# Self-attention, cross-attention, GEGLU and feed-forward blocks over grouped rows

A Trainium2 kernel in raw Bass, and a series of changes to it. Each change is traced through the code, then its result is given.

The kernel runs five phases (`SELF`, `CROSS`, `GEGLU`, `CROSS2`, `FFN`) over eight groups of 256 rows, and each engine has its own program for a group. TensorE (PE) fills three rotating PSUM banks, `stage[n % 3]`, and raises `full`. ScalarE and VectorE copy the banks out and raise `act` and `dve`. `Counts` replays the work in Python and gives the semaphore value that each wait needs, with a separate running total for each semaphore name. Within a group the attention phases score against `kt`, take the softmax in `pr`, turn it through `scp` into `pt`, and multiply by the values in `zt` (`vb` in `CROSS2`), while keys and normalised rows of the next groups are prepared.

## The inputs

The reference program's inputs, by name, type and shape:

~~~text
x: float32 [32, 64, 128]
ctx_768: float32 [32, 64, 96]
L0_xattn_Wq1: float32 [128, 1024]
L0_xattn_Wk1: float32 [128, 1024]
L0_xattn_Wv1: float32 [128, 1024]
L0_xattn_Wo1: float32 [1024, 128]
L0_xattn_bo1: float32 [128]
L0_xattn_Wq2: float32 [128, 1024]
L0_xattn_Wk2: float32 [96, 1024]
L0_xattn_Wv2: float32 [96, 1024]
L0_xattn_Wo2: float32 [1024, 128]
L0_xattn_bo2: float32 [128]
L0_xattn_Wp: float32 [128, 1024]
L0_xattn_bp: float32 [1024]
L0_xattn_Wf: float32 [512, 128]
L0_xattn_bf: float32 [128]
L0_xattn_g1: float32 [128]
L0_xattn_b1: float32 [128]
L0_xattn_g2: float32 [128]
L0_xattn_b2: float32 [128]
L0_xattn_g3: float32 [128]
L0_xattn_b3: float32 [128]
L1_xattn_Wq: float32 [128, 128]
L1_xattn_bq: float32 [128]
L1_xattn_Wk: float32 [96, 128]
L1_xattn_bk: float32 [128]
L1_xattn_Wv: float32 [96, 128]
L1_xattn_bv: float32 [128]
L1_xattn_Wo: float32 [128, 128]
L1_xattn_bo: float32 [128]
L1_xattn_ln_g: float32 [128]
L1_xattn_ln_b: float32 [128]
L1_xattn_W1: float32 [128, 512]
L1_xattn_b1: float32 [512]
L1_xattn_W2: float32 [512, 128]
L1_xattn_b2: float32 [128]
~~~

## The kernel

This version passes the check below. Parts that the changes do not touch are left out, as marked.

~~~python
import concourse.bass as bass
from concourse import mybir
from contextlib import ExitStack
F32 = mybir.dt.float32
F32R = mybir.dt.float32r
ACT = mybir.ActivationFunctionType
ALU = mybir.AluOpType
AX = mybir.AxisListType
B, N, D, C = 32, 64, 128, 96
H, DH = 16, 64
H1 = D // H
FF = 4 * D
EPS = 1e-5
ROWS = 128
TILES = B * N // ROWS
T = 2
GB = T * ROWS // N
GR = T * ROWS
GROUPS = TILES // T
PAIRS = H // 2
BANK = 512
SELF, CROSS, GEGLU, CROSS2, FFN = range(5)
PHASES = 5
WITH_CTX = (CROSS, CROSS2)
K_BY_DVE = (3, 4)
Z_BY_ACT = (0, 1, 2)
def copiers(kind, i):
    if kind in ("fa", "fb"):
        return 1, 1
    if kind == "wt":
        return (1, 0) if i % 2 == 0 else (0, 1)
    if kind == "k":
        return (0, 1) if i in K_BY_DVE else (1, 0)
    if kind == "z":
        return (2, 0) if i in Z_BY_ACT else (1, 1)
    if kind in ("x", "qk", "at", "up1"):
        return 1, 0
    return 0, 1
# ... lines 39 to 42 left out
    def ahead(self, k):
        if self.first + k < GROUPS:
            return Step(self.phase, self.first + k, self.turn, self.turns)
        assert self.turn is None
        return Step(self.phase + 1, self.first + k - GROUPS) if self.phase + 1 < PHASES else None
    def before(self):
        return Step(self.phase, self.first - 1, self.turn, self.turns) if self.first > 0 else None
    def at(self, scale, offset=0):
        if self.turn is None:
            return self.first * scale + offset
        return self.turn * (2 * scale) + (self.first * scale + offset)
class Counts:
    def __init__(self):
# ... lines 56 to 61 left out
        for p in range(PHASES):
            for g in range(GROUPS):
                self.group(p, g)
    def tick(self, name, key, n=1):
        self.total[name] = self.total.get(name, 0) + n
        self.value[(name, *key)] = self.total[name]
    def use(self, kind, p, g, i=0):
        self.tick("full", (kind, p, g, i))
        for name, n in zip(("act", "dve"), copiers("up1" if kind == "up" and p == FFN else kind, i)):
            self.tick(name, (kind, p, g, i), n)
        self.uses.append((kind, p, g, i))
    def fold(self, p):
        for kind, n in (("wt", 6), ("fa", 4), ("fb", 4)):
            for i in range(n):
                self.use(kind, p, 0, i)
    def x(self, p, g):
        if p != CROSS2:
            for name in ("stats", "mean", "rstd", "biased"):
                self.tick(name, (p, g))
            if p == FFN:
                self.tick("summed2", (p, g))
        self.tick("normed", (p, g))
        if p != CROSS2:
            self.tick("high", (p, g))
            self.tick("rest", (p, g))
        if p in WITH_CTX:
            self.tick(f"ctx{g % 2}", (p, g), 16)
            self.tick("ctx_turned", (p, g))
        self.use("x", p, g)
    def p(self, p, g):
        for kind, n in {SELF: [("k", 8)], CROSS: [("k", 8)], CROSS2: [("qk", 1), ("v", 1)]}.get(p, [("up", 4)]):
            for i in range(n):
                self.use(kind, p, g, i)
                if kind == "up" and p == GEGLU:
                    self.tick("gelu", (p, g, i))
        if p == CROSS2:
            for t in range(T):
                self.tick("masked", (p, g, t))
    def group(self, p, g):
        self.start[("act", p, g)] = self.total["act"]
        self.start[("dve", p, g)] = self.total["dve"]
        self.start[("uses", p, g)] = len(self.uses)
        one, two = Step(p, g).ahead(1), Step(p, g).ahead(2)
        if p in (SELF, CROSS):
            for t in range(T):
                self.softmax(p, g, t)
            if one.phase != GEGLU:
                self.p(one.phase, one.first)
            for i in range(8):
                self.use("z", p, g, i)
            if one.phase == GEGLU:
                self.p(one.phase, one.first)
            for t in range(T):
                self.turned(p, g, t)
            self.x(two.phase, two.first)
            self.tick("out0", (p, g))
            self.use("out1", p, g)
        elif p == CROSS2:
            if one.phase == CROSS2:
                self.p(one.phase, one.first)
            self.softmax(p, g, 1)
            if g > 0:
                self.finish(p, g - 1)
            self.turned(p, g, 0)
            if one.phase == CROSS2:
                self.x(two.phase, two.first)
            self.tick("out0", (p, g))
            self.turned(p, g, 1)
# ... lines 130 to 146 left out
    def softmax(self, p, g, t):
        for name in ("scores", "max", "shifted", "exp"):
            self.tick(name, (p, g, t))
        if p != CROSS2:
            for name in ("sums", "recip", "probs"):
                self.tick(name, (p, g, t))
    def turned(self, p, g, t):
        for c in range(2):
            self.tick("turned", (p, g, t, c))
        self.tick("pt_act", (p, g, t))
        if p != CROSS2:
            self.tick("pt_dve", (p, g, t))
    def finish(self, p, g):
        self.use("at", p, g)
        self.use("wo", p, g)
# ... lines 162 to 169 left out
    def at(self, name, step, *rest, kind=None):
        head = (name,) if kind is None else (name, kind)
        tail = rest if kind is None else (rest or (0,))
        return self.linear(lambda g: self.value[(*head, step.phase, g, *tail)], step)
    def start_of(self, name, step):
        return self.linear(lambda g: self.start[(name, step.phase, g)], step)
    def bank(self, kind, step, i=0):
        return self.uses.index((kind, step.phase, step.first, i)) % 3
def attention_blocks(nc, w, out):
    cnt = Counts()
    ctx = ExitStack()
    with ctx:
        def sb(name, shape, dt=F32):
            return ctx.enter_context(nc.sbuf_tensor(name, shape, dt))
        def ps(name, shape):
            return ctx.enter_context(nc.psum_tensor(name, shape, F32))
        def sem(name):
            return ctx.enter_context(nc.semaphore(name))
# ... lines 188 to 234 left out
        BIAS = 100
        FIRST_VECTORS = {G1: "L0_xattn_g1", B1_: "L0_xattn_b1", BIAS + BO1: "L0_xattn_bo1"}
        VECTORS = {G2: "L0_xattn_g2", B2_: "L0_xattn_b2", G3: "L0_xattn_g3", B3_: "L0_xattn_b3", G4: "L1_xattn_ln_g",
# ... lines 238 to 285 left out
        def row_slice(buf, step, t=0, n=1):
            return buf[:, bass.ds(step.at(T * D, t * D), n * D)]
        def each_group(eng, body, tail_ffn=2):
            for p in range(PHASES):
                lead, tail = (2 if p == CROSS2 else 0), (tail_ffn if p == FFN else 2)
                for g in range(lead):
                    body(Step(p, g))
                turns = (GROUPS - tail - lead) // 2
                with eng.Fori(0, turns) as turn:
                    body(Step(p, lead, turn, turns))
                    body(Step(p, lead + 1, turn, turns))
                for g in range(GROUPS - tail, GROUPS):
                    body(Step(p, g))
        def halves(ap):
            return ap.rearrange("p (h n) -> p h n", n=N)
# ... lines 301 to 314 left out
        def value_copy(s, i, b):
            t, e, c = i // 4, i // 2 % 2, i % 2
            bank = stage[cnt.bank("z", s, i)]
            return (zt[64 * e:64 * e + 64, 2 * t + b, 4 * c:4 * c + 4, :],
                    bank[64 * b:64 * b + 64, :].rearrange("p (a d) -> p a d", a=4))
# ... lines 320 to 376 left out
        def _(pe):
            def stage_for(kind, step, i=0):
                n = cnt.uses.index((kind, step.phase, step.first, i))
                return n, stage[n % 3]
# ... lines 381 to 401 left out
            def fold(p):
                s0 = Step(p, 0)
                for m, key in enumerate("kqv"):
                    k = C if p == CROSS and key != "q" else D
                    pe.wait_ge(loaded_w[p][key], 16)
                    for c in range(2):
                        n, bank = stage_for("wt", s0, 2 * m + c)
                        wait_stage(n, None)
                        for q in range(4):
                            last = nc.tensor.transpose(bank[:, q * 128:q * 128 + k],
                                                       raw[p][key][0:k, (4 * c + q) * 128:(4 * c + q + 1) * 128],
                                                       ident[0:k, 0:k])
                        last.then_inc(full, 1)
                pe.wait_ge(act, cnt.at("act", s0, 4, kind="wt"))
                pe.wait_ge(dve, cnt.at("dve", s0, 5, kind="wt"))
                k = kdim[p]
                for i in range(4):
                    c, e = divmod(i, 2)
                    n, bank = stage_for("fa", s0, i)
                    wait_stage(n, None)
                    for q in range(4):
                        last = nc.tensor.matmul(bank[0:k, q * D:(q + 1) * D],
                                                turned_w["k"][64 * e:64 * e + 64, 4 * c + q, 0:k],
                                                turned_w["q"][64 * e:64 * e + 64, 4 * c + q, :], start=True, stop=True)
                    last.then_inc(full, 1)
                pe.wait_ge(loaded_w[p]["o"], 16)
                for i in range(4):
                    c, e = divmod(i, 2)
                    n, bank = stage_for("fb", s0, i)
                    wait_stage(n, None)
                    for q in range(4):
                        last = nc.tensor.matmul(bank[0:k, q * D:(q + 1) * D],
                                                turned_w["v"][64 * e:64 * e + 64, 4 * c + q, 0:k],
                                                raw[p]["o"][64 * e:64 * e + 64, (4 * c + q) * D:(4 * c + q + 1) * D],
                                                start=True, stop=True)
                    last.then_inc(full, 1)
            def x_step(s, group):
                n, bank = stage_for("x", s)
                wait_stage(n, group)
                pe.wait_ge(normed, cnt.at("normed", s))
                if s.phase in WITH_CTX:
                    pe.wait_ge(ctx_loaded[s.parity], cnt.at(f"ctx{s.parity}", s))
                    for t in range(T):
                        last = nc.tensor.transpose(bank[0:C, GR + t * ROWS:GR + (t + 1) * ROWS],
                                                   ctx_in[s.parity][:, t, :], ident[:, :])
                    last.then_inc(ctx_turned, 1)
                for t in range(T):
                    last = nc.tensor.transpose(bank[:, t * ROWS:(t + 1) * ROWS], xn[:, t, :], ident[:, :])
                last.then_inc(full, 1)
            def p_step(s, group):
                par = s.parity
                if s.phase != CROSS2:
                    pe.wait_ge(rest, cnt.at("rest", s))
                if s.phase in (SELF, CROSS):
                    k = kdim[s.phase]
                    if s.phase == SELF and group is None:
                        pe.wait_ge(act, cnt.at("act", Step(SELF, 0), 3, kind="fb"))
                        pe.wait_ge(dve, cnt.at("dve", Step(SELF, 0), 3, kind="fb"))
                    for i in range(8):
                        n, bank = stage_for("k", s, i)
# ... lines 462 to 479 left out
                else:
                    if s.turn is None and s.first == 0:
                        pe.wait_ge(rest_w, 1 if s.phase == GEGLU else 2)
                    for i in range(4):
                        n, bank = stage_for("up", s, i)
# ... lines 485 to 491 left out
                                         [m[:, :] for m in src[par]])
                        last.then_inc(full, 1)
            def scores_step(s, t):
                if s.phase == CROSS2:
                    pe.wait_ge(masked, cnt.at("masked", s, t))
                stat = (qT if s.phase == CROSS2 else xT)[s.parity]
                for c in range(2):
                    for b in range(2):
                        last = nc.tensor.matmul(scp[64 * b:64 * b + 64, 2 * t + c, :],
                                                stat[:, (2 * t + b) * N:(2 * t + b + 1) * N],
                                                kt[:, 2 * t + b, 8 * c:8 * c + 8, :], start=True, stop=True)
                last.then_inc(scores, 1)
            def z_step(s):
                k = kdim[s.phase]
                for i in range(8):
                    t, e, c = i // 4, i // 2 % 2, i % 2
                    n, bank = stage_for("z", s, i)
                    wait_stage(n, s)
                    last = three(bank[:, :], [m[0:k, t * ROWS:(t + 1) * ROWS] for m in src[s.parity]],
                                 [m[0:k, e, 4 * c:4 * c + 4, :] for m in fold_b[s.phase]])
                    last.then_inc(full, 1)
            def turn_step(s, t):
                if s.phase == CROSS2:
                    pe.wait_ge(exped, cnt.at("exp", s, t))
                else:
                    pe.wait_ge(probs, cnt.at("probs", s, t))
                for c in range(2):
                    for q in range(4):
                        a = 4 * c + q
                        last = nc.tensor.transpose(scp[:, 2 * t + c, q * 128:(q + 1) * 128],
                                                   pr[t][:, a * 128:(a + 1) * 128], ident[:, :])
                    last.then_inc(turned, 1)
            def out_step(s, t):
                if t == 0:
                    bank, done = out0p, out0
                else:
                    n, bank = stage_for("out1", s)
                    wait_stage(n, s)
                    done = full
                pe.wait_ge(pt_act, cnt.at("pt_act", s, t))
                if s.phase != CROSS2:
                    pe.wait_ge(pt_dve, cnt.at("pt_dve", s, t))
                if s.phase != CROSS2 and t == 0:
                    pe.wait_ge(act, cnt.at("act", s, 7, kind="z"))
                    pe.wait_ge(dve, cnt.at("dve", s, 7, kind="z"))
                for a in range(PAIRS):
                    for b in range(2):
                        if s.phase == CROSS2:
                            v = 2 * (H1 + 1)
                            last = nc.tensor.matmul(bank[64 * b:64 * b + 64, a * v:(a + 1) * v],
                                                    pt[t][:, a, 64 * b:64 * b + 64],
                                                    vb[s.parity][:, 2 * t + b, a, :], start=True, stop=True)
                        else:
                            last = nc.tensor.matmul(bank[64 * b:64 * b + 64, 0:D], pt[t][:, a, 64 * b:64 * b + 64],
                                                    zt[:, 2 * t + b, a, :], start=(a == 0), stop=(a == PAIRS - 1))
                last.then_inc(done, 1)
            def at_step(s, group):
                n, bank = stage_for("at", s)
                wait_stage(n, group)
                pe.wait_ge(dve, cnt.at("dve", s, kind="out1"))
                for t in range(T):
                    last = nc.tensor.transpose(bank[:, t * ROWS:(t + 1) * ROWS], att[:, t, :], ident[:, :])
                last.then_inc(full, 1)
            def wo_step(s, group):
                n, bank = stage_for("wo", s)
                wait_stage(n, group)
                pe.wait_ge(act, cnt.at("act", s, kind="at"))
                for t in range(T):
                    last = nc.tensor.matmul(bank[:, t * D:(t + 1) * D], attT[:, t * ROWS:(t + 1) * ROWS],
                                            wo1[:, :], start=True, stop=True)
                last.then_inc(full, 1)
            def group(s):
                one, two = s.ahead(1), s.ahead(2)
                pe.wait_ge(act, cnt.start_of("act", s))
                pe.wait_ge(dve, cnt.start_of("dve", s) - 1)
                if s.phase in (SELF, CROSS):
                    scores_step(s, 0)
                    scores_step(s, 1)
                    if one.phase != GEGLU:
                        p_step(one, s)
                    z_step(s)
                    if one.phase == GEGLU:
                        p_step(one, s)
                    turn_step(s, 0)
                    turn_step(s, 1)
                    x_step(two, s)
                    out_step(s, 0)
                    out_step(s, 1)
                elif s.phase == CROSS2:
                    before, last = s.before(), one.phase != CROSS2
                    if not last:
                        p_step(one, s)
                    scores_step(s, 1)
                    if before:
                        at_step(before, s)
                    turn_step(s, 0)
                    if before:
                        wo_step(before, s)
                    if not last:
# ... lines 591 to 601 left out
                else:
# ... lines 603 to 612 left out
                                                    hid[s.parity][:, i, t * ROWS:(t + 1) * ROWS], wd[:, i, :],
                                                    start=(i == 0), stop=(i == FF // 128 - 1))
                    last.then_inc(full, 1)
                    if one and one.phase == CROSS2:
                        scores_step(one, 0)
            pe.wait_ge(made_ident, 2)
            fold(SELF)
            x_step(Step(SELF, 0), None)
            x_step(Step(SELF, 1), None)
            fold(CROSS)
            p_step(Step(SELF, 0), None)
            pe.wait_ge(loaded_ffn, 16 * 8)
            each_group(pe, group)
        @block.scalar
        def _(sc):
            def copy(dst, s):
                return nc.scalar.activation(dst, s, ACT.Copy)
            def fold(p):
                s0, k = Step(p, 0), kdim[p]
                for m, key in enumerate("kqv"):
                    kk = k if key != "q" else D
                    sc.wait_ge(full, cnt.at("full", s0, 2 * m, kind="wt"))
                    bank = stage[cnt.bank("wt", s0, 2 * m)]
                    copy(turned_w[key][:, 0:4, 0:kk],
                         bank[:, :].rearrange("p (q k) -> p q k", q=4)[:, :, 0:kk]).then_inc(act, 1)
                for kind, dst in (("fa", fold_a[p]), ("fb", fold_b[p])):
                    for i in range(4):
                        c, e = divmod(i, 2)
                        sc.wait_ge(full, cnt.at("full", s0, i, kind=kind))
                        bank = stage[cnt.bank(kind, s0, i)]
                        copy(parts(kind, dst[0], c, e, k),
                             bank[0:k, :].rearrange("p (q d) -> p q d", q=4)).then_inc(act, 1)
            def x_step(s):
                sc.wait_ge(full, cnt.at("full", s, kind="x"))
                bank = stage[cnt.bank("x", s)]
                if s.phase == CROSS2:
                    last = copy(xT[s.parity][:, :], bank[:, 0:GR])
                else:
                    g = {SELF: G1, CROSS: G2, GEGLU: G3, FFN: G4}[s.phase]
                    last = nc.scalar.activation(xT[s.parity][:, :], bank[:, 0:GR], ACT.Identity,
                                                scale=cols[:, g:g + 1], bias=cols[:, g + 1:g + 2])
                if s.phase in WITH_CTX:
                    last = copy(cT[s.parity][:, :], bank[0:C, GR:2 * GR])
                last.then_inc(act, 1)
                if s.phase == CROSS2:
                    return
                k = C if s.phase == CROSS else D
                sc.wait_ge(act, cnt.at("act", s, kind="x"))
                copy(src[s.parity][0][0:k, :], (cT if s.phase == CROSS else xT)[s.parity][:, :]).then_inc(high, 1)
            def p_step(s, which=None):
                par = s.parity
                if s.phase in (SELF, CROSS):
                    for i in which:
                        if i in K_BY_DVE:
                            continue
                        sc.wait_ge(full, cnt.at("full", s, i, kind="k"))
                        copy(*key_copy(s, i)).then_inc(act, 1)
                elif s.phase == CROSS2:
                    sc.wait_ge(full, cnt.at("full", s, kind="qk"))
                    bank = stage[cnt.bank("qk", s)]
                    nc.scalar.activation(qT[par][:, :], bank[:, 0:GR], ACT.Identity, bias=cols[:, BQ:BQ + 1])
                    nc.scalar.activation(kT[par][:, :], bank[:, GR:2 * GR], ACT.Identity,
                                         bias=cols[:, BK:BK + 1]).then_inc(act, 1)
                else:
                    for i in range(4):
                        sc.wait_ge(full, cnt.at("full", s, i, kind="up"))
                        bank = stage[cnt.bank("up", s, i)]
                        if s.phase == GEGLU:
                            if i >= 2:
                                sc.wait_ge(dve, cnt.at("dve", s, i - 2, kind="up"))
                            nc.scalar.activation(ge[i % 2][:, :], bank[:, GR:2 * GR], ACT.Gelu,
                                                 bias=cols[:, BP + 4 + i:BP + 5 + i]).then_inc(gelued, 1)
                        else:
                            nc.scalar.activation(hid[par][:, i, :], bank[:, 0:GR], ACT.Gelu,
                                                 bias=cols[:, BF1 + i:BF1 + i + 1]).then_inc(act, 1)
            def exp_step(s, t):
                sc.wait_ge(shifted, cnt.at("shifted", s, t))
                nc.scalar.activation(pr[t][:, :], pr[t][:, :], ACT.Exp, scale=scale[s.phase]).then_inc(exped, 1)
            def pt_step(s, t):
                banks = 2 if s.phase == CROSS2 else 1
                for c in range(banks):
                    sc.wait_ge(turned, cnt.at("turned", s, t, c))
                    last = copy(pt[t][:, 4 * c:4 * c + 4, :],
                                scp[:, 2 * t + c, :].rearrange("p (q n) -> p q n", q=4))
                last.then_inc(pt_act, 1)
            def at_step(s):
                sc.wait_ge(full, cnt.at("full", s, kind="at"))
                copy(attT[:, :], stage[cnt.bank("at", s)][:, 0:GR]).then_inc(act, 1)
            def group(s):
                one, two = s.ahead(1), s.ahead(2)
                if s.phase in (SELF, CROSS):
                    exp_step(s, 0)
                    if one.phase == GEGLU:
                        exp_step(s, 1)
                    else:
                        p_step(one, range(3))
                        exp_step(s, 1)
                        p_step(one, range(3, 8))
                    for i in range(8):
                        sc.wait_ge(full, cnt.at("full", s, i, kind="z"))
                        for b in range(2 if i in Z_BY_ACT else 1):
                            copy(*value_copy(s, i, b)).then_inc(act, 1)
                    if one.phase == GEGLU:
                        p_step(one)
                    pt_step(s, 0)
                    pt_step(s, 1)
                    x_step(two)
                elif s.phase == CROSS2:
                    before, last = s.before(), one.phase != CROSS2
                    if not last:
                        p_step(one)
                    exp_step(s, 0)
                    if before:
                        at_step(before)
                    pt_step(s, 0)
                    if not last:
                        x_step(two)
                    exp_step(s, 1)
                    pt_step(s, 1)
                    if last:
                        x_step(two)
                        p_step(one)
                        at_step(s)
                else:
                    if one:
                        p_step(one)
                    if two:
                        x_step(two)
            sc.wait_ge(made_ident, 2)
            nc.scalar.activation(seen_act[:, :], ident[:, 0:1], ACT.Exp)
            fold(SELF)
            sc.wait_ge(loaded_first, 16 * len(FIRST_VECTORS))
            x_step(Step(SELF, 0))
            x_step(Step(SELF, 1))
            fold(CROSS)
            p_step(Step(SELF, 0), range(8))
            sc.wait_ge(loaded_ffn, 16 * 8)
            copy(wp_s[0][:, :], wp[:, :]).then_inc(high_w, 1)
            copy(w1_s[0][:, :], w1[:, :]).then_inc(high_w, 1)
            sc.wait_ge(loaded_small, 16 * len(VECTORS))
            each_group(sc, group)
        @block.vector
        def _(ve):
            def fold_turn(p):
                s0, k = Step(p, 0), kdim[p]
                for m, key in enumerate("kqv"):
                    kk = k if key != "q" else D
                    ve.wait_ge(full, cnt.at("full", s0, 2 * m + 1, kind="wt"))
                    bank = stage[cnt.bank("wt", s0, 2 * m + 1)]
                    nc.vector.tensor_copy(turned_w[key][:, 4:8, 0:kk],
                                          bank[:, :].rearrange("p (q k) -> p q k", q=4)[:, :, 0:kk]).then_inc(dve, 1)
            def fold_rest(p, kind, dst):
                s0, k = Step(p, 0), kdim[p]
                for i in range(4):
                    c, e = divmod(i, 2)
                    ve.wait_ge(act, cnt.at("act", s0, i, kind=kind))
                    bank = stage[cnt.bank(kind, s0, i)]
                    nc.vector.tensor_tensor(parts(kind, dst[1], c, e, k),
                                            bank[0:k, :].rearrange("p (q d) -> p q d", q=4),
                                            parts(kind, dst[0].bitcast(F32), c, e, k), ALU.subtract).then_inc(dve, 1)
            def stats_step(s):
                buf = rows2 if s.phase == FFN else rows
                for t in range(T):
                    last = nc.vector.bn_stats(stats[s.parity][:, t, :], row_slice(buf, s, t))
                last.then_inc(stated, 1)
                ve.wait_ge(stated, cnt.at("stats", s))
                nc.vector.tensor_copy(seen[:, :], stats[s.parity][:, T - 1, 0:1])
                for t in range(T):
                    last = nc.vector.bn_aggr(mv[s.parity][:, t, :], stats[s.parity][:, t, :])
                last.then_inc(meaned, 1)
                ve.wait_ge(meaned, cnt.at("mean", s))
                nc.vector.tensor_scalar(veps[s.parity][:, :], mv[s.parity][:, :, 1], EPS, None, ALU.add)\
                    .then_inc(epsed, 1)
            def norm_step(s):
                if s.phase == CROSS2:
                    nc.vector.tensor_copy(xn[:, :, :], row_slice(rows, s, 0, T).rearrange("p (t d) -> p t d", t=T))\
                        .then_inc(normed, 1)
                    return
                ve.wait_ge(rooted, cnt.at("rstd", s))
                buf = rows2 if s.phase == FFN else rows
                for t in range(T):
                    last = nc.vector.tensor_scalar(xn[:, t, :], row_slice(buf, s, t), mv[s.parity][:, t, 0:1],
                                                   rstd[s.parity][:, t:t + 1], ALU.subtract, ALU.mult)
                last.then_inc(normed, 1)
            def p_step(s, which=range(4)):
                par = s.parity
                if s.phase in (SELF, CROSS):
                    for i in K_BY_DVE:
                        ve.wait_ge(full, cnt.at("full", s, i, kind="k"))
                        nc.vector.tensor_copy(*key_copy(s, i)).then_inc(dve, 1)
                elif s.phase == CROSS2 and which[0] == 0:
                    ve.wait_ge(full, cnt.at("full", s, kind="v"))
                    bank = stage[cnt.bank("v", s)]
                    for t in range(T):
                        for b in range(2):
                            for e in range(2):
                                h = slice(64 * b, 64 * b + 64)
                                v = bank[h, t * D:(t + 1) * D].rearrange("p (a e d) -> p a e d", e=2, d=H1)[:, :, e, :]
                                vv = bias[h, BV, :].rearrange("p (a e d) -> p a e d", e=2, d=H1)[:, :, e, :]
                                last = nc.vector.tensor_tensor(
                                    vb[par][64 * e:64 * e + 64, 2 * t + b, :, e * (H1 + 1):e * (H1 + 1) + H1],
                                    v, vv, ALU.add)
                    last.then_inc(dve, 1)
                elif s.phase == GEGLU:
                    for i in which:
                        ve.wait_ge(gelued, cnt.at("gelu", s, i))
                        bank = stage[cnt.bank("up", s, i)]
                        nc.vector.scalar_tensor_tensor(hid[par][:, i, :], bank[:, 0:GR], cols[:, BP + i:BP + i + 1],
                                                       ge[i % 2][:, :], op0=ALU.add, op1=ALU.mult).then_inc(dve, 1)
            def max_step(s, t):
                ve.wait_ge(scores, cnt.at("scores", s, t))
                sc3 = scp[:, 2 * t:2 * t + 2, :].rearrange("p c (h n) -> p (c h) n", n=N)
                nc.vector.tensor_reduce(mx[:, t, :], sc3, AX.X, ALU.max).then_inc(maxed, 1)
                ve.wait_ge(maxed, cnt.at("max", s, t))
                nc.vector.tensor_tensor(halves(pr[t][:, :]), sc3, mx[:, t, :, None].to_broadcast([ROWS, H, N]),
                                        ALU.subtract).then_inc(shifted, 1)
            def sum_step(s, t):
                ve.wait_ge(exped, cnt.at("exp", s, t))
                nc.vector.tensor_reduce(sm[:, t, :], halves(pr[t][:, :]), AX.X, ALU.add).then_inc(summed, 1)
                ve.wait_ge(summed, cnt.at("sums", s, t))
                nc.vector.reciprocal(rc[:, t, :], sm[:, t, :]).then_inc(recip, 1)
            def out_step(s, t):
                if t == 0:
                    ve.wait_ge(out0, cnt.at("out0", s))
                    bank = out0p
                else:
                    ve.wait_ge(full, cnt.at("full", s, kind="out1"))
                    bank = stage[cnt.bank("out1", s)]
                if s.phase == CROSS2:
                    o = bank[:, 0:H * (H1 + 1)].rearrange("p (h v) -> p h v", v=H1 + 1)
                    nc.vector.reciprocal(rc[:, t, :, None], o[:, :, H1:H1 + 1]).then_inc(normr, 1)
                    ve.wait_ge(normr, cnt.at("norm", s, t))
                    last = nc.vector.tensor_tensor(att[:, t, :].rearrange("p (h v) -> p h v", v=H1), o[:, :, 0:H1],
                                                   rc[:, t, :, None].to_broadcast([ROWS, H, H1]), ALU.mult)
                    if t == 1:
                        last.then_inc(dve, 1)
                else:
                    r = row_slice(rows, s, t)
                    last = nc.vector.tensor_tensor(r, bank[:, 0:D], r, ALU.add)
                    if t == 1:
                        last.then_inc(dve, 1)
            def wo_step(s):
                ve.wait_ge(full, cnt.at("full", s, kind="wo"))
                bank = stage[cnt.bank("wo", s)]
                nc.vector.tensor_tensor(row_slice(rows2, s, 0, T).rearrange("p (t d) -> p t d", t=T),
                                        bank[:, 0:GR].rearrange("p (t d) -> p t d", t=T),
                                        bias[:, None, BO3, :].to_broadcast([ROWS, T, D]), ALU.add).then_inc(dve, 1)
            def group(s):
                one, two = s.ahead(1), s.ahead(2)
                if s.phase in (SELF, CROSS):
                    stats_step(two)
                    max_step(s, 0)
                    max_step(s, 1)
                    norm_step(two)
                    if one.phase != GEGLU:
                        p_step(one)
                    sum_step(s, 0)
                    sum_step(s, 1)
                    for i in range(8):
                        if i not in Z_BY_ACT:
                            ve.wait_ge(full, cnt.at("full", s, i, kind="z"))
                            nc.vector.tensor_copy(*value_copy(s, i, 1)).then_inc(dve, 1)
                    if one.phase == GEGLU:
                        p_step(one)
                    for t in range(T):
                        ve.wait_ge(turned, cnt.at("turned", s, t, 1))
                        nc.vector.tensor_copy(pt[t][:, 4:8, :],
                                              scp[:, 2 * t + 1, :].rearrange("p (q n) -> p q n", q=4)).then_inc(pt_dve, 1)
                    out_step(s, 0)
                    out_step(s, 1)
                elif s.phase == CROSS2:
                    before, last = s.before(), one.phase != CROSS2
                    max_step(s, 0)
                    if before:
                        out_step(before, 1)
                    if last:
                        max_step(s, 1)
                    if two.phase == FFN:
                        stats_step(two)
                    norm_step(two)
                    if not last:
# ... lines 894 to 902 left out
                else:
# ... lines 904 to 909 left out
                    elif two:
                        norm_step(two)
                        if s.ahead(3):
                            stats_step(s.ahead(3))
                    ve.wait_ge(full, cnt.at("full", s, kind="down"))
                    if s.phase == GEGLU:
                        ve.wait_ge(biased, cnt.at("biased", s))
                    else:
                        ve.wait_ge(summed2, cnt.at("summed2", s))
                    bank = stage[cnt.bank("down", s)]
                    r = row_slice(rows if s.phase == GEGLU else rows2, s, 0, T)
                    nc.vector.tensor_tensor(r, bank[:, 0:GR], r, ALU.add).then_inc(dve, 1)
            fold_turn(SELF)
            ve.wait_ge(loaded_rows[0], 16)
            stats_step(Step(SELF, 0))
            stats_step(Step(SELF, 1))
            fold_rest(SELF, "fa", fold_a[SELF])
            norm_step(Step(SELF, 0))
            fold_rest(SELF, "fb", fold_b[SELF])
            ve.wait_ge(full, cnt.at("full", Step(SELF, 0), kind="x"))
            norm_step(Step(SELF, 1))
            fold_turn(CROSS)
            fold_rest(CROSS, "fa", fold_a[CROSS])
            fold_rest(CROSS, "fb", fold_b[CROSS])
            p_step(Step(SELF, 0))
            ve.wait_ge(loaded_rows[1], 48)
            ve.wait_ge(loaded_small, 16 * len(VECTORS))
            each_group(ve, group, tail_ffn=4)
        @block.gpsimd
        def _(gp):
# ... lines 940 to 958 left out
            def rstd_step(s):
                gp.wait_ge(epsed, cnt.at("rstd", s))
                nc.gpsimd.tensor_tensor(rstd[s.parity][:, :], veps[s.parity][:, :], neghalf[:, :], ALU.pow)\
                    .then_inc(rooted, 1)
            def bias_step(s):
                if s.phase == CROSS2:
                    return
                gp.wait_ge(normed, cnt.at("normed", s))
                buf = rows2 if s.phase == FFN else rows
                r = row_slice(buf, s, 0, T)
                r3 = r.rearrange("p (t d) -> p t d", t=T)
                b = {SELF: BO1, CROSS: BO2, GEGLU: BFF, FFN: BLAST}[s.phase]
                nc.gpsimd.tensor_tensor(r3, r3, bias[:, None, b, :].to_broadcast([ROWS, T, D]), ALU.add)\
                    .then_inc(biased, 1)
                if s.phase == FFN:
                    gp.wait_ge(biased, cnt.at("biased", s))
                    nc.gpsimd.tensor_tensor(r, r, row_slice(rows, s, 0, T), ALU.add).then_inc(summed2, 1)
            def rest_step(s):
                if s.phase == CROSS2:
                    return
                k = C if s.phase == CROSS else D
                gp.wait_ge(high, cnt.at("high", s))
                hp, rp = src[s.parity]
                nc.gpsimd.tensor_tensor(rp[0:k, :], (cT if s.phase == CROSS else xT)[s.parity][:, :],
                                        hp.bitcast(F32)[0:k, :], ALU.subtract).then_inc(rest, 1)
            def mask_step(s, group):
                gp.wait_ge(act, cnt.at("act", s, kind="qk"))
                for t in range(T):
                    if group.phase == CROSS2:
                        gp.wait_ge(scores, cnt.at("scores", group, t))
                    for b in (2 * t, 2 * t + 1):
                        last = nc.gpsimd.tensor_tensor(kt[:, b, :, :],
                                                       kT[s.parity][:, None, b * N:(b + 1) * N].to_broadcast([D, H, N]),
                                                       headmask[:, :, None].to_broadcast([D, H, N]), ALU.mult)
                    last.then_inc(masked, 1)
            def group(s):
                one, two = s.ahead(1), s.ahead(2)
                if s.phase != FFN and two.phase != CROSS2:
                    rstd_step(two)
                if s.phase in (SELF, CROSS):
                    bias_step(two)
                    for t in range(T):
                        gp.wait_ge(recip, cnt.at("recip", s, t))
                        nc.gpsimd.tensor_tensor(halves(pr[t][:, :]), halves(pr[t][:, :]),
                                                rc[:, t, :, None].to_broadcast([ROWS, H, N]), ALU.mult).then_inc(probs, 1)
                    rest_step(two)
                else:
                    if one and one.phase == CROSS2:
                        mask_step(one, s)
                    if one is None or one.phase == FFN:
                        three = s.ahead(3)
                        if three:
                            rstd_step(three)
                    if two:
                        rest_step(two)
                        bias_step(two)
            gp.wait_ge(loaded_first, 16 * len(FIRST_VECTORS))
            gp.wait_ge(made_half, 1)
# ... lines 1017 to 1028 left out
_OUTS = [((B, N, D), "float32")]
def kernel(**inputs):
# ... lines 1031 to 1036 left out
    for name, value in inputs.items():
        a = _np.ascontiguousarray(value)
        arrays[f"in_{name}_dram"] = a
        aps[name] = nc.dram_tensor(f"in_{name}_dram", a.shape, _mybir.dt.from_np(a.dtype), kind="ExternalInput").ap()
    outs = [nc.dram_tensor(f"out_{i}_dram", shape, _mybir.dt.from_np(_np.dtype(dtype)), kind="ExternalOutput").ap()
# ... lines 1042 to 1046 left out
~~~

## The check

Each version is built for the chip and then run in the instruction-level simulator with its race detector on. The run must end, and the outputs must be finite and agree with the reference within bounds. A version can fail by a data race (a PSUM bank conflict among them), a semaphore race, a deadlock, NaN or inf, wrong values, a read of memory that it has not written, or a refusal by the build. The simulator fills memory that was never written with NaN and refuses most reads of bytes that still belong to an earlier tile.

## Change 1, to the kernel above

~~~diff
--- before.py
+++ after.py
@@ -531,10 +531,11 @@
                 pe.wait_ge(pt_act, cnt.at("pt_act", s, t))
                 if s.phase != CROSS2:
                     pe.wait_ge(pt_dve, cnt.at("pt_dve", s, t))
-                if s.phase != CROSS2 and t == 0:
-                    pe.wait_ge(act, cnt.at("act", s, 7, kind="z"))
-                    pe.wait_ge(dve, cnt.at("dve", s, 7, kind="z"))
                 for a in range(PAIRS):
+                    if s.phase != CROSS2 and a % 4 == 0:
+                        i = 4 * t + 2 + a // 4
+                        pe.wait_ge(act, cnt.at("act", s, i, kind="z"))
+                        pe.wait_ge(dve, cnt.at("dve", s, i, kind="z"))
                     for b in range(2):
                         if s.phase == CROSS2:
                             v = 2 * (H1 + 1)
~~~

In `out_step`, outside CROSS2, the wait for value copy 7 is replaced by waits on `act` and `dve` before pairs 0 and 4. Two things are to be checked: whether the counts of copy `4 * t + 2 + a // 4` cover every `zt` slice the following matmuls read, and whether everything after `out_step(s, 0)` stays ordered without the wait for copy 7.

For pair `a`, the matmuls read `zt[:, 2 * t + b, a, :]` on all partitions and for both `b`. `value_copy` for `i` writes 64 partitions chosen by `e` and pairs `4 * c` to `4 * c + 3`. Pairs 0 to 3 therefore need copies `4t` and `4t + 2`, and pairs 4 to 7 need `4t + 1` and `4t + 3`. Counts are cumulative, and the Trainium skill's PSUM page calls the ScalarE and VectorE queues strict FIFO. The wait on `4t + 2` covers the first four pairs, and the wait on `4t + 3` covers the rest. Copies 0 to 2 put both halves on `act`.

Later in the group only `out_step(s, 1)` reads `zt`, and its wait at `a == 4` names copy 7 itself. The removed wait also protected `out0p`, because `start_of("dve", s) - 1` leaves out the previous group's `out1`. Now the `dve` wait before pair 0 names copy 2, whose value is at least the full start count. VectorE reads `out0p` before it raises that `out1` count, so the overwrite stays ordered.

Verdict: it passes the check.

Result: the version passed the check.

## Change 2, on top of change 1

~~~diff
--- before.py
+++ after.py
@@ -22,7 +22,7 @@
 SELF, CROSS, GEGLU, CROSS2, FFN = range(5)
 PHASES = 5
 WITH_CTX = (CROSS, CROSS2)
-K_BY_DVE = (3, 4)
+K_BY_DVE = (4, 5)
 Z_BY_ACT = (0, 1, 2)
 def copiers(kind, i):
     if kind in ("fa", "fb"):
@@ -501,9 +501,9 @@
                                                 stat[:, (2 * t + b) * N:(2 * t + b + 1) * N],
                                                 kt[:, 2 * t + b, 8 * c:8 * c + 8, :], start=True, stop=True)
                 last.then_inc(scores, 1)
-            def z_step(s):
+            def z_step(s, banks):
                 k = kdim[s.phase]
-                for i in range(8):
+                for i in banks:
                     t, e, c = i // 4, i // 2 % 2, i % 2
                     n, bank = stage_for("z", s, i)
                     wait_stage(n, s)
@@ -570,13 +570,16 @@
                     scores_step(s, 1)
                     if one.phase != GEGLU:
                         p_step(one, s)
-                    z_step(s)
+                    z_step(s, (0, 1, 2))
+                    turn_step(s, 0)
+                    z_step(s, (3,))
+                    out_step(s, 0)
+                    z_step(s, (4, 5, 6))
+                    turn_step(s, 1)
+                    z_step(s, (7,))
                     if one.phase == GEGLU:
                         p_step(one, s)
-                    turn_step(s, 0)
-                    turn_step(s, 1)
                     x_step(two, s)
-                    out_step(s, 0)
                     out_step(s, 1)
                 elif s.phase == CROSS2:
                     before, last = s.before(), one.phase != CROSS2
@@ -623,6 +626,7 @@
             fold(CROSS)
             p_step(Step(SELF, 0), None)
             pe.wait_ge(loaded_ffn, 16 * 8)
+            pe.wait_ge(dve, cnt.start[("dve", SELF, 0)])
             each_group(pe, group)
         @block.scalar
         def _(sc):
@@ -696,6 +700,11 @@
                     last = copy(pt[t][:, 4 * c:4 * c + 4, :],
                                 scp[:, 2 * t + c, :].rearrange("p (q n) -> p q n", q=4))
                 last.then_inc(pt_act, 1)
+            def z_step(s, banks):
+                for i in banks:
+                    sc.wait_ge(full, cnt.at("full", s, i, kind="z"))
+                    for b in range(2 if i in Z_BY_ACT else 1):
+                        copy(*value_copy(s, i, b)).then_inc(act, 1)
             def at_step(s):
                 sc.wait_ge(full, cnt.at("full", s, kind="at"))
                 copy(attT[:, :], stage[cnt.bank("at", s)][:, 0:GR]).then_inc(act, 1)
@@ -704,19 +713,20 @@
                 if s.phase in (SELF, CROSS):
                     exp_step(s, 0)
                     if one.phase == GEGLU:
+                        z_step(s, (0,))
                         exp_step(s, 1)
+                        z_step(s, (1, 2))
                     else:
-                        p_step(one, range(3))
+                        p_step(one, range(4))
                         exp_step(s, 1)
-                        p_step(one, range(3, 8))
-                    for i in range(8):
-                        sc.wait_ge(full, cnt.at("full", s, i, kind="z"))
-                        for b in range(2 if i in Z_BY_ACT else 1):
-                            copy(*value_copy(s, i, b)).then_inc(act, 1)
+                        p_step(one, range(4, 8))
+                        z_step(s, (0, 1, 2))
+                    pt_step(s, 0)
+                    z_step(s, (3, 4, 5, 6))
+                    pt_step(s, 1)
+                    z_step(s, (7,))
                     if one.phase == GEGLU:
                         p_step(one)
-                    pt_step(s, 0)
-                    pt_step(s, 1)
                     x_step(two)
                 elif s.phase == CROSS2:
                     before, last = s.before(), one.phase != CROSS2
@@ -832,6 +842,15 @@
                 nc.vector.tensor_reduce(sm[:, t, :], halves(pr[t][:, :]), AX.X, ALU.add).then_inc(summed, 1)
                 ve.wait_ge(summed, cnt.at("sums", s, t))
                 nc.vector.reciprocal(rc[:, t, :], sm[:, t, :]).then_inc(recip, 1)
+            def z_step(s, banks):
+                for i in banks:
+                    if i not in Z_BY_ACT:
+                        ve.wait_ge(full, cnt.at("full", s, i, kind="z"))
+                        nc.vector.tensor_copy(*value_copy(s, i, 1)).then_inc(dve, 1)
+            def pt_step(s, t):
+                ve.wait_ge(turned, cnt.at("turned", s, t, 1))
+                nc.vector.tensor_copy(pt[t][:, 4:8, :],
+                                      scp[:, 2 * t + 1, :].rearrange("p (q n) -> p q n", q=4)).then_inc(pt_dve, 1)
             def out_step(s, t):
                 if t == 0:
                     ve.wait_ge(out0, cnt.at("out0", s))
@@ -864,22 +883,20 @@
                     stats_step(two)
                     max_step(s, 0)
                     max_step(s, 1)
-                    norm_step(two)
+                    sum_step(s, 0)
                     if one.phase != GEGLU:
                         p_step(one)
-                    sum_step(s, 0)
                     sum_step(s, 1)
-                    for i in range(8):
-                        if i not in Z_BY_ACT:
-                            ve.wait_ge(full, cnt.at("full", s, i, kind="z"))
-                            nc.vector.tensor_copy(*value_copy(s, i, 1)).then_inc(dve, 1)
+                    norm_step(two)
+                    z_step(s, (0, 1, 2))
+                    pt_step(s, 0)
+                    z_step(s, (3, 4))
+                    out_step(s, 0)
+                    z_step(s, (5, 6))
+                    pt_step(s, 1)
+                    z_step(s, (7,))
                     if one.phase == GEGLU:
                         p_step(one)
-                    for t in range(T):
-                        ve.wait_ge(turned, cnt.at("turned", s, t, 1))
-                        nc.vector.tensor_copy(pt[t][:, 4:8, :],
-                                              scp[:, 2 * t + 1, :].rearrange("p (q n) -> p q n", q=4)).then_inc(pt_dve, 1)
-                    out_step(s, 0)
                     out_step(s, 1)
                 elif s.phase == CROSS2:
                     before, last = s.before(), one.phase != CROSS2
@@ -997,11 +1014,11 @@
                 if s.phase != FFN and two.phase != CROSS2:
                     rstd_step(two)
                 if s.phase in (SELF, CROSS):
-                    bias_step(two)
                     for t in range(T):
                         gp.wait_ge(recip, cnt.at("recip", s, t))
                         nc.gpsimd.tensor_tensor(halves(pr[t][:, :]), halves(pr[t][:, :]),
                                                 rc[:, t, :, None].to_broadcast([ROWS, H, N]), ALU.mult).then_inc(probs, 1)
+                    bias_step(two)
                     rest_step(two)
                 else:
                     if one and one.phase == CROSS2:
~~~

The change interleaves value banks, turns and outputs per `t` on PE, ScalarE and VectorE, gives key copies 4 and 5 to VectorE, and adds a `dve` wait before the PE's `each_group`. Two things are to be checked: whether the new engine orders contain no circular wait through `stage`, `probs` and `turned`, and whether `act`, `dve` and `full` still rise in the order `Counts` assumes.

PE fills value banks 0 to 2, turns `t = 0`, fills bank 3, runs `out_step(s, 0)`, then fills 4 to 6, turns `t = 1` and fills 7. With three banks, bank `i` needs copy `i - 3`. ScalarE makes copies 0 to 2 before `pt_step(s, 0)`, whose turn needs `probs`, and those need `sum_step(s, 0)` and, before them on GpSimd, `rstd_step(two)`, fed by VectorE's opening `stats_step(two)`. Bank 3 is full before `out_step(s, 0)` waits for copy 3. Banks 4 to 6 need copies 1 to 3, and bank 7 needs copy 4, which precedes the second `pt_step`. Key bank 7 needs VectorE's copy 4, which follows an exponential that ScalarE issues first. No wait points backwards.

`out_step(s, 0)` uses `out0p`, so `full` still rises through keys, values, any `GEGLU` banks, `x` and `out1`. `act` takes keys 0 to 3, 6, 7, then the values, then `x`. `dve` takes keys 4, 5, values 3 to 7, any `GEGLU` banks, then `out1`. `Counts` lists the same. Before the first group `dve` totals 11 + 11 + 2 = 24, and the added wait asks for all 24, so key copy 5 precedes the scores.

Verdict: it passes the check.

Result: the version passed the check.

## Change 3, on top of change 2

~~~diff
--- before.py
+++ after.py
@@ -22,7 +22,7 @@
 SELF, CROSS, GEGLU, CROSS2, FFN = range(5)
 PHASES = 5
 WITH_CTX = (CROSS, CROSS2)
-K_BY_DVE = (4, 5)
+K_BY_DVE = (3, 4)
 Z_BY_ACT = (0, 1, 2)
 def copiers(kind, i):
     if kind in ("fa", "fb"):
@@ -626,7 +626,6 @@
             fold(CROSS)
             p_step(Step(SELF, 0), None)
             pe.wait_ge(loaded_ffn, 16 * 8)
-            pe.wait_ge(dve, cnt.start[("dve", SELF, 0)])
             each_group(pe, group)
         @block.scalar
         def _(sc):
~~~

VectorE's key copies become 3 and 4, and the PE's `dve` wait before `each_group` is removed. Two things are to be checked: whether both VectorE copies into `kt` are waited for before the first `scores_step` given `start_of("dve", s) - 1`, and whether key copies split by `range(4)` on ScalarE keep pace with `stage` reuse without a circular wait.

Before `each_group`, VectorE raises `dve` by 3 + 4 + 4 in each of two folds and by 2 for its key copies, 24 in all. `start_of("dve", s) - 1` asks for 23 in the first group, one short of key copy 4. PE's earlier `p_step(Step(SELF, 0), None)` takes banks from `stage[n % 3]`: key bank 6 reuses the bank that copy 3 reads, and key bank 7 the one that copy 4 reads. Each refill has to follow its copy, and the scores follow both refills in PE's program. Both writes into `kt` therefore precede the first read. In later `SELF` and `CROSS` groups the count left out is `out1`.

On ScalarE, `range(4)` now yields copies 0, 1, 2, then `exp_step(s, 1)`, then 5 to 7. Key banks 3 to 5 need copies 0 to 2, which in this group follow only `exp_step(s, 0)` on ScalarE. Key banks 6 and 7 need VectorE's copies, which follow `sum_step(s, 0)` and so that same exponential. `exp_step(s, 1)` needs `max_step(s, 1)`, which comes earlier on VectorE. Value banks 0 to 2 need copies 5 to 7, whose banks are full by then, so no circle forms.

Verdict: it passes the check.

Result: the version passed the check.

## Change 4, on top of change 2

~~~diff
--- before.py
+++ after.py
@@ -22,7 +22,7 @@
 SELF, CROSS, GEGLU, CROSS2, FFN = range(5)
 PHASES = 5
 WITH_CTX = (CROSS, CROSS2)
-K_BY_DVE = (4, 5)
+K_BY_DVE = (4, 6)
 Z_BY_ACT = (0, 1, 2)
 def copiers(kind, i):
     if kind in ("fa", "fb"):
@@ -107,14 +107,15 @@
                 self.softmax(p, g, t)
             if one.phase != GEGLU:
                 self.p(one.phase, one.first)
-            for i in range(8):
-                self.use("z", p, g, i)
+            for t in range(T):
+                for i in range(4):
+                    self.use("z", p, g, 4 * t + i)
+                self.turned(p, g, t)
+                if t == 0:
+                    self.tick("out0", (p, g))
             if one.phase == GEGLU:
                 self.p(one.phase, one.first)
-            for t in range(T):
-                self.turned(p, g, t)
             self.x(two.phase, two.first)
-            self.tick("out0", (p, g))
             self.use("out1", p, g)
         elif p == CROSS2:
             if one.phase == CROSS2:
@@ -626,7 +627,6 @@
             fold(CROSS)
             p_step(Step(SELF, 0), None)
             pe.wait_ge(loaded_ffn, 16 * 8)
-            pe.wait_ge(dve, cnt.start[("dve", SELF, 0)])
             each_group(pe, group)
         @block.scalar
         def _(sc):
~~~

VectorE's key copies become 4 and 6, `Counts.group` lists value banks and turns per `t`, and the PE's `dve` wait before `each_group` is removed. Two things are to be checked: whether the reordered `Counts.group` gives every semaphore values matching engine order, and whether both VectorE copies into `kt` are waited for before the first group's `scores_step` calls read them.

`tick` keeps one total per name. Listing values, turns and `out0` per `t` alters only how different names interleave. `full`, `act` and `dve` still pass through values 0 to 7 in order, `turned` through `t = 0` and `t = 1`, and `out0` once per group. `uses` receives the same sequence, because turns add nothing to it. Every value still matches the engines.

The two `scores_step` calls read all four blocks and sixteen heads of `kt`. Before the first group `dve` rises by 11 in each of two folds and by 2 for key copies 4 and 6, to 24, with copy 6 last. `start_of("dve", s) - 1` asks for 23, which is reached with copy 4. Bank reuse adds only copy 4 again: key bank 7 is the last one PE fills, and it takes that copy's bank. Copy 6's bank is next taken by key bank 1 of the following group, after the scores. The `act` wait counts ScalarE's copies alone. Nothing orders copy 6 before PE's matmuls, so they read `kt` in a data race.

Verdict: it fails with a data race.

Result: the version failed with a data race.

~~~text
RaceCondition: Single-core race (core 0)
READ(kt) without proper synchronization with prior op WRITE(kt) which is DVE instruction #40, but this READ is only synchronized with DVE instructions through #39.
Prior Instruction I-3923 : DVE TensorCopy wait:S[stage_full]>=37 out=[dt.float32@kt_set+768:[[4096, 128], [64, 2], [1024, 4], [1, 64]]] in=[dt.float32@stage0_set:[[512, 128], [1, 512]]]  update:S[stage_copied_dve]++1
Current Instruction I-457 :  PE Matmult out=[dt.float32@scp_set+512:[[2048, 64], [1, 512]]] in=[dt.float32@kt_set+512:[[4096, 128], [1, 512]], dt.float32@xT0_set:[[256, 128], [1, 64]]] start_tensor_calc=True stop_tensor_calc=True tile_size=(128, 64) tile_position=(0, 0) 
~~~

## Change 5, to the kernel above

~~~diff
--- before.py
+++ after.py
@@ -695,27 +695,35 @@
                     last = copy(pt[t][:, 4 * c:4 * c + 4, :],
                                 scp[:, 2 * t + c, :].rearrange("p (q n) -> p q n", q=4))
                 last.then_inc(pt_act, 1)
+            def z_step(s, banks):
+                for i in banks:
+                    sc.wait_ge(full, cnt.at("full", s, i, kind="z"))
+                    for b in range(2 if i in Z_BY_ACT else 1):
+                        copy(*value_copy(s, i, b)).then_inc(act, 1)
             def at_step(s):
                 sc.wait_ge(full, cnt.at("full", s, kind="at"))
                 copy(attT[:, :], stage[cnt.bank("at", s)][:, 0:GR]).then_inc(act, 1)
             def group(s):
                 one, two = s.ahead(1), s.ahead(2)
                 if s.phase in (SELF, CROSS):
-                    exp_step(s, 0)
                     if one.phase == GEGLU:
+                        exp_step(s, 0)
+                        z_step(s, (0,))
                         exp_step(s, 1)
+                        z_step(s, (1, 2))
                     else:
-                        p_step(one, range(3))
+                        p_step(one, range(2))
+                        exp_step(s, 0)
+                        p_step(one, range(2, 5))
                         exp_step(s, 1)
-                        p_step(one, range(3, 8))
-                    for i in range(8):
-                        sc.wait_ge(full, cnt.at("full", s, i, kind="z"))
-                        for b in range(2 if i in Z_BY_ACT else 1):
-                            copy(*value_copy(s, i, b)).then_inc(act, 1)
+                        p_step(one, range(5, 8))
+                        z_step(s, (0, 1, 2))
+                    pt_step(s, 0)
+                    z_step(s, (3, 4, 5, 6))
+                    pt_step(s, 1)
+                    z_step(s, (7,))
                     if one.phase == GEGLU:
                         p_step(one)
-                    pt_step(s, 0)
-                    pt_step(s, 1)
                     x_step(two)
                 elif s.phase == CROSS2:
                     before, last = s.before(), one.phase != CROSS2
~~~

On ScalarE only, the value copies move into `z_step` and are interleaved with `exp_step` and `pt_step`, and two key copies precede `exp_step(s, 0)`. Two things are to be checked: whether key copies ahead of `exp_step(s, 0)` leave no engine in a circular wait, and whether `pt_step(s, 0)` can get `turned` from the PE's order before ScalarE releases value bank 3.

ScalarE now makes key copies 0 and 1 before `exp_step(s, 0)`. PE fills those banks directly after both `scores_step` calls, and `shifted` comes from VectorE's `max_step`, which needs only scores. Key banks 3 and 4 then have their banks back, and copy 2 follows the exponential. VectorE makes copies 3 and 4 before it waits on `exped`. This place closes no circle.

PE's program still runs all of `z_step(s)` before `turn_step(s, 0)`. Let A be `act` at the group's start. Six key copies bring it to A + 6, and value copies 0 to 2, two each, to A + 12. ScalarE then enters `pt_step(s, 0)` and waits for `turned`. PE fills value banks 3, 4 and 5 over copies 0, 1 and 2. Bank 6 takes the bank of value bank 3 through `stage[n % 3]`, so it needs ScalarE's copy 3, count A + 13. That copy stands behind `pt_step(s, 0)`, and the `turned` that would release it stands behind banks 6 and 7 on PE. Each engine waits for the other, a deadlock in the first group.

Verdict: it deadlocks.

Result: the version deadlocked.

~~~text
DeadlockException: Deadlock detected!
simulate(): machine quiescent with 8 timeline(s) still parked — deadlock:
  Core 0: PE waits for ACT, ACT waits for PE.
  The program has branches, so an instruction said to be still to come may never run.
  Core 0: PE is stuck at I-574 (RegisterAlu, just before kernel.py:399): stage_copied_act (Sem101) is 42 and must be >= 43. ACT I-2953 (Activation, kernel.py:629) adds 1 on each pass of its loop, and ACT is stuck in that loop at I-3004; 177 more instructions would add to it.
  Core 0: ACT is stuck at I-3004 (Activation, kernel.py:629): turned (Sem110) is 0 and must be >= 1. PE I-596 (Matmult, kernel.py:521) would add 1, but comes 13 instructions after I-574, where PE is stuck; 55 more instructions would add to it.
[cut]
~~~

## Change 6, on top of change 2

~~~diff
--- before.py
+++ after.py
@@ -107,14 +107,15 @@
                 self.softmax(p, g, t)
             if one.phase != GEGLU:
                 self.p(one.phase, one.first)
-            for i in range(8):
-                self.use("z", p, g, i)
+            for t in range(T):
+                for i in range(4):
+                    self.use("z", p, g, 4 * t + i)
+                self.turned(p, g, t)
+                if t == 0:
+                    self.tick("out0", (p, g))
             if one.phase == GEGLU:
                 self.p(one.phase, one.first)
-            for t in range(T):
-                self.turned(p, g, t)
             self.x(two.phase, two.first)
-            self.tick("out0", (p, g))
             self.use("out1", p, g)
         elif p == CROSS2:
             if one.phase == CROSS2:
@@ -626,7 +627,6 @@
             fold(CROSS)
             p_step(Step(SELF, 0), None)
             pe.wait_ge(loaded_ffn, 16 * 8)
-            pe.wait_ge(dve, cnt.start[("dve", SELF, 0)])
             each_group(pe, group)
         @block.scalar
         def _(sc):
~~~

`Counts.group` now lists value banks, turns and `out0` per `t`, and the PE's `dve` wait before `each_group` is removed. Two things are to be checked: whether the new listing leaves `uses` and each semaphore's values in the order the engines follow, and whether key copies 4 and 5 into `kt` are waited for before the first group's `scores_step` calls.

`Counts.tick` adds to `self.total[name]`, one total per semaphore name, and only `use` appends to `uses`. The new listing passes values 0 to 3, the first turn and `out0`, values 4 to 7, then the second turn. Within `full`, `act`, `dve`, `turned`, `pt_act`, `pt_dve` and `out0` the sequence is what it was, and `uses` still runs keys, values, any `GEGLU` banks, `x`, `out1`. The engines follow that order, so this place holds.

The removed line asked for `cnt.start[("dve", SELF, 0)]`: 11 increments from each of two folds and one each from key copies 4 and 5, 24 in all. What remains is `start_of("dve", s) - 1`, or 23, and VectorE reaches 23 with copy 4. PE's key bank 7 reuses copy 4's bank, which again proves only copy 4. Copy 5's bank is first reused by key bank 0 of the next group, later in PE's program than `scores_step(s, 0)` and `scores_step(s, 1)`. Those calls read all of `kt`. PE can therefore start a scores matmul while VectorE's copy 5 into `kt` is unfinished, which is a data race.

Verdict: it fails with a data race.

Result: the version failed with a data race.

~~~text
RaceCondition: Single-core race (core 0)
READ(kt) without proper synchronization with prior op WRITE(kt) which is DVE instruction #40, but this READ is only synchronized with DVE instructions through #39.
Prior Instruction I-3923 : DVE TensorCopy wait:S[stage_full]>=36 out=[dt.float32@kt_set+640:[[4096, 128], [64, 2], [1024, 4], [1, 64]]] in=[dt.float32@stage2_set:[[512, 128], [1, 512]]]  update:S[stage_copied_dve]++1
Current Instruction I-457 :  PE Matmult out=[dt.float32@scp_set+512:[[2048, 64], [1, 512]]] in=[dt.float32@kt_set+512:[[4096, 128], [1, 512]], dt.float32@xT0_set:[[256, 128], [1, 64]]] start_tensor_calc=True stop_tensor_calc=True tile_size=(128, 64) tile_position=(0, 0) 
~~~

## Change 7, on top of change 2

~~~diff
--- before.py
+++ after.py
@@ -22,7 +22,7 @@
 SELF, CROSS, GEGLU, CROSS2, FFN = range(5)
 PHASES = 5
 WITH_CTX = (CROSS, CROSS2)
-K_BY_DVE = (4, 5)
+K_BY_DVE = (3, 4)
 Z_BY_ACT = (0, 1, 2)
 def copiers(kind, i):
     if kind in ("fa", "fb"):
@@ -107,14 +107,15 @@
                 self.softmax(p, g, t)
             if one.phase != GEGLU:
                 self.p(one.phase, one.first)
-            for i in range(8):
-                self.use("z", p, g, i)
+            for t in range(T):
+                for i in range(4):
+                    self.use("z", p, g, 4 * t + i)
+                self.turned(p, g, t)
+                if t == 0:
+                    self.tick("out0", (p, g))
             if one.phase == GEGLU:
                 self.p(one.phase, one.first)
-            for t in range(T):
-                self.turned(p, g, t)
             self.x(two.phase, two.first)
-            self.tick("out0", (p, g))
             self.use("out1", p, g)
         elif p == CROSS2:
             if one.phase == CROSS2:
@@ -626,7 +627,6 @@
             fold(CROSS)
             p_step(Step(SELF, 0), None)
             pe.wait_ge(loaded_ffn, 16 * 8)
-            pe.wait_ge(dve, cnt.start[("dve", SELF, 0)])
             each_group(pe, group)
         @block.scalar
         def _(sc):
@@ -1014,11 +1014,11 @@
                 if s.phase != FFN and two.phase != CROSS2:
                     rstd_step(two)
                 if s.phase in (SELF, CROSS):
+                    bias_step(two)
                     for t in range(T):
                         gp.wait_ge(recip, cnt.at("recip", s, t))
                         nc.gpsimd.tensor_tensor(halves(pr[t][:, :]), halves(pr[t][:, :]),
                                                 rc[:, t, :, None].to_broadcast([ROWS, H, N]), ALU.mult).then_inc(probs, 1)
-                    bias_step(two)
                     rest_step(two)
                 else:
                     if one and one.phase == CROSS2:
~~~

VectorE's key copies become 3 and 4, `Counts.group` lists work per `t`, the PE's `dve` wait is removed, and `bias_step(two)` precedes the `probs` loop. Two things are to be checked: whether GpSimd's wait on `normed` there closes no cycle with VectorE, and whether both VectorE copies into `kt` are waited for before the first group's `scores_step` calls.

GpSimd now runs `rstd_step(two)`, `bias_step(two)`, then the `probs` loop. `bias_step` waits for `normed`, which VectorE raises in `norm_step(two)` after `sum_step(s, 1)`. Up to there VectorE needs scores, `exped` for both tiles, key banks 3 and 4, and `rooted`, which GpSimd raises before `bias_step`. PE gives the scores and key banks before `turn_step(s, 0)`, its first wait on `probs`. ScalarE gives both exponentials before `pt_step(s, 0)`, its first wait on `turned`. Nothing ahead of `normed` needs `probs`, so no cycle closes. The per-`t` listing in `Counts.group` leaves each name's own sequence as it was.

For the first group `dve` reaches 11 + 11 + 2 = 24, and `start_of("dve", s) - 1` asks for 23. PE has by then filled key banks 6 and 7, which reuse through `stage[n % 3]` the banks that copies 3 and 4 read. Those refills must follow both copies, and the scores follow the refills in PE's program. Each VectorE write into `kt` is therefore complete before it is read, and later `SELF` and `CROSS` groups leave out only `out1`.

Verdict: it passes the check.

Result: the version passed the check.

## Change 8, on top of change 2

~~~diff
--- before.py
+++ after.py
@@ -22,7 +22,7 @@
 SELF, CROSS, GEGLU, CROSS2, FFN = range(5)
 PHASES = 5
 WITH_CTX = (CROSS, CROSS2)
-K_BY_DVE = (4, 5)
+K_BY_DVE = (3, 4)
 Z_BY_ACT = (0, 1, 2)
 def copiers(kind, i):
     if kind in ("fa", "fb"):
@@ -626,7 +626,6 @@
             fold(CROSS)
             p_step(Step(SELF, 0), None)
             pe.wait_ge(loaded_ffn, 16 * 8)
-            pe.wait_ge(dve, cnt.start[("dve", SELF, 0)])
             each_group(pe, group)
         @block.scalar
         def _(sc):
@@ -717,9 +716,9 @@
                         exp_step(s, 1)
                         z_step(s, (1, 2))
                     else:
-                        p_step(one, range(4))
+                        p_step(one, range(3))
                         exp_step(s, 1)
-                        p_step(one, range(4, 8))
+                        p_step(one, range(3, 8))
                         z_step(s, (0, 1, 2))
                     pt_step(s, 0)
                     z_step(s, (3, 4, 5, 6))
@@ -883,11 +882,11 @@
                     stats_step(two)
                     max_step(s, 0)
                     max_step(s, 1)
-                    sum_step(s, 0)
                     if one.phase != GEGLU:
                         p_step(one)
+                    sum_step(s, 0)
+                    norm_step(two)
                     sum_step(s, 1)
-                    norm_step(two)
                     z_step(s, (0, 1, 2))
                     pt_step(s, 0)
                     z_step(s, (3, 4))
@@ -1014,11 +1013,11 @@
                 if s.phase != FFN and two.phase != CROSS2:
                     rstd_step(two)
                 if s.phase in (SELF, CROSS):
+                    bias_step(two)
                     for t in range(T):
                         gp.wait_ge(recip, cnt.at("recip", s, t))
                         nc.gpsimd.tensor_tensor(halves(pr[t][:, :]), halves(pr[t][:, :]),
                                                 rc[:, t, :, None].to_broadcast([ROWS, H, N]), ALU.mult).then_inc(probs, 1)
-                    bias_step(two)
                     rest_step(two)
                 else:
                     if one and one.phase == CROSS2:
~~~

VectorE's key copies become 3 and 4 and precede `sum_step(s, 0)`, `norm_step(two)` and `bias_step(two)` move earlier, and the PE's `dve` wait is removed. Two things are to be checked: whether both VectorE copies into `kt` are waited for before the first group's `scores_step` calls, and whether the order through `normed`, `recip` and `probs` has no circular wait.

Two folds and two key copies raise `dve` to 11 + 11 + 2 = 24, while the first group's `start_of("dve", s) - 1` asks for 23, which may leave out copy 4. PE's prologue has already filled key banks 6 and 7. They take the banks of key banks 3 and 4 through `stage[n % 3]`, so VectorE's copies 3 and 4 had to finish first. `scores_step` comes after those fills in PE's program, and both writes into `kt` are covered.

VectorE's order is now `max_step` twice, key copies 3 and 4, `sum_step(s, 0)`, `norm_step(two)`, `sum_step(s, 1)`. Key banks 3 and 4 need ScalarE's copies 0 and 1, which follow `exp_step(s, 0)` and so, in this group, wait on VectorE only for the first maximum. `norm_step` needs `rooted`, from GpSimd's first step. `normed` releases `bias_step(two)`, and then `probs` takes `recip` for each tile. The second `recip` needs `exp_step(s, 1)`, which ScalarE reaches after copy 2. PE first waits for `probs` at `turn_step(s, 0)`, after it has filled all key banks. Every wait looks to earlier work, so there is no circle.

Verdict: it passes the check.

Result: the version passed the check.
